# A change to a kernel

A Trainium2 kernel in raw Bass. Each change is traced through the code before it is run; then its result is given, and at the end why.

## The inputs

The reference program's inputs, by name, type and shape:

~~~text
L0_attn_x: float32 [4, 1024, 128]
L0_attn_ln1_w: float32 [128]
L0_attn_ln2_w: float32 [128]
L0_attn_w_in: float32 [256, 128]
L0_attn_w_gate: float32 [256, 128]
L0_attn_a_param: float32 [256]
L0_attn_w_a: float32 [256, 256]
L0_attn_w_out: float32 [128, 256]
L0_attn_w_mlp_gate: float32 [512, 128]
L0_attn_w_mlp_up: float32 [512, 128]
L0_attn_w_mlp_down: float32 [128, 512]
L0_ffn_gate_w: float32 [128, 8]
L0_ffn_Wg: float32 [8, 128, 352]
L0_ffn_Wu: float32 [8, 128, 352]
L0_ffn_Wd: float32 [8, 352, 128]
L0_ffn_Sg: float32 [128, 176]
L0_ffn_Su: float32 [128, 176]
L0_ffn_Sd: float32 [176, 128]
~~~

## The kernel

This version passes the check below. Parts that the changes do not touch are left out, as marked.

~~~python
from contextlib import ExitStack
import concourse.bass as bass
from concourse import mybir
F32 = mybir.dt.float32
F32R = mybir.dt.float32r
I32 = mybir.dt.int32
ALU = mybir.AluOpType
ACT = mybir.ActivationFunctionType
AX = mybir.AxisListType
P = 128
def gated_recurrent_moe_kernel(
    nc: bass.Bass,
# ... lines 13 to 31 left out
):
    BATCH, T, H = x.shape
    REC = w_in.shape[0]
    INTER = w_mlp_gate.shape[0]
    E, _, I = Wg.shape
    IS = Sg.shape[1]
    TOK = BATCH * T
    NT = TOK // P
    BT = 4
    BLK = BT * P
    NB = TOK // BLK
    RC = REC // P
    IC = INTER // P
# ... lines 45 to 52 left out
    ROOM = 2 * NT * E + TILES * E + NT * (P + 6)
# ... lines 54 to 56 left out
    slots = nc.dram_tensor("slots", (SLOTS, P), F32, kind="Internal").ap()
    moved = nc.dram_tensor("moved", (SLOTS, P), F32, kind="Internal").ap()
    with ExitStack() as ctx:
        def sb(name, shape, dt=F32):
            return ctx.enter_context(nc.sbuf_tensor(name, shape, dt))
        def sem(name):
            return ctx.enter_context(nc.semaphore(name))
        pair = [ctx.enter_context(nc.psum_tensor(f"pair{i}", [P, 2, 512], F32)) for i in range(3)]
        turned = ctx.enter_context(nc.psum_tensor("turned", [P, 512], F32))
        bytok = ctx.enter_context(nc.psum_tensor("bytok", [P, 512], F32))
        xn = sb("xn", [P, NT, P])
        ident = sb("ident", [P, P])
# ... lines 69 to 72 left out
        raw_router = sb("raw_router", [P, E])
        ln1 = sb("ln1", [P, 1])
        ln2 = sb("ln2", [P, 1])
        ap_sb = sb("ap_sb", [P, RC])
        ap_half = sb("ap_half", [P, RC])
        NREC = 3 * RC
        w_hi = sb("w_hi", [P, NREC + 2 * IC, P], F32R)
        w_lo = sb("w_lo", [P, NREC + 2 * IC, P], F32R)
        wout_t = sb("wout_t", [P, RC, P])
        wdown_t = sb("wdown_t", [P, IC, P])
# ... lines 83 to 89 stand in the diff
        mv = sb("mv", [P, NT, 2])
        std = sb("std", [P, NT])
        rstd = sb("rstd", [P, NT])
        msq = sb("msq", [P, NT])
        rms1 = sb("rms1", [P, NT])
        r1 = sb("r1", [P, NT])
        part_hi = sb("part_hi", [P, BLK], F32R)
        part_lo = sb("part_lo", [P, BLK], F32R)
# ... lines 98 to 108 left out
        tiles = sb("tiles", [P, E])
# ... lines 110 to 115 left out
        h_tok = sb("h_tok", [P, BT, P])
        hT_hi = sb("hT_hi", [P, BLK], F32R)
        hT_lo = sb("hT_lo", [P, BLK], F32R)
# ... lines 119 to 127 left out
        decay = sb("decay", [P, RC, BLK])
        state = sb("state", [P, RC, BLK])
# ... lines 130 to 137 left out
        ssq = sb("ssq", [P, BT])
        rms2 = sb("rms2", [P, BT])
        r2 = sb("r2", [P, BT])
        h2_tok = sb("h2_tok", [P, BT, P])
# ... lines 142 to 147 stand in the diff
        actT = rec_room[:, 0 : 2 * EC * P].rearrange("p (k d) -> p k d", k=2)
        silu_e = rec_room[:, 2 * RC * BLK : 2 * RC * BLK + 2 * I].rearrange("p (k d) -> p k d", k=2)
        y_tile = state[:, :, :].rearrange("p a b -> p (a b)")[:, 0 : 4 * P].rearrange("p (k d) -> p k d", d=P)
        act_e = sb("act_e", [P, 2, EC * P])
# ... lines 152 to 156 left out
        def carve(base, at, shape):
            size = 1
            for n in shape[1:]:
                size *= n
            flat = base[:, at[0] : at[0] + size]
            at[0] += size
            assert at[0] <= base.shape[1]
            if len(shape) == 2:
                return flat
            if len(shape) == 3:
                return flat.rearrange("p (a b) -> p a b", b=shape[2])
            assert len(shape) == 5
            return flat.rearrange("p (a b c d) -> p a b c d", b=shape[2], c=shape[3], d=shape[4])
        rec_raw = [0]
        raw_rec = carve(rec_room, rec_raw, [P, 2 * RC, P])
        raw_a = carve(rec_room, rec_raw, [P, RC, REC])
        raw_out = carve(rec_room, rec_raw, [P, REC])
        raw_down = carve(rec_room, rec_raw, [P, INTER])
        wa_t = carve(rec_room, rec_raw, [P, RC, REC])
        act_raw = [0]
        raw_mlp = carve(act_room, act_raw, [P, 2 * IC, P])
        raw_shared = carve(act_room, act_raw, [P, 2, SC * P])
        scaled = carve(act_room, act_raw, [P, NREC + 2 * IC, P])
        room = sb("room", [P, ROOM])
        early = [0]
        rank_of = carve(room, early, [P, NT, E])
        tile_no = carve(room, early, [P, TILES, E])
        restart = carve(room, early, [P, E, NT])
# ... lines 185 to 191 stand in the diff
        scratch = carve(room, routing, [P, NT, E])
        chosen = carve(room, routing, [P, E, NT])
        ranked = carve(room, routing, [P, 2, E * NT])
        ranks = ranked[:, 0, :].rearrange("p (e t) -> p e t", t=NT)
        count = ranked[:, 1, :].rearrange("p (e t) -> p e t", t=NT)
        steps = carve(room, routing, [P, E, NT])
        offset = carve(room, routing, [P, E, NT])
        slot = carve(room, routing, [P, E, NT])
        passed = carve(room, routing, [P, TILES, E])
# ... lines 201 to 206 stand in the diff
        up_loaded = sem("up_loaded")
        down_loaded = sem("down_loaded")
        zeroed = sem("zeroed")
# ... lines 210 to 216 left out
        rms1_done = sem("rms1_done")
        xn_done = sem("xn_done")
        ranks_taken = sem("ranks_taken")
        normal_done = sem("normal_done")
        x_tok_done = sem("x_tok_done")
        rstd_done = sem("rstd_done")
        wT_done = sem("wT_done")
        wT_taken = sem("wT_taken")
        waT_done = sem("waT_done")
        scaled_done = sem("scaled_done")
# ... lines 227 to 233 stand in the diff
        feed_done = sem("feed_done")
        scan_done = sem("scan_done")
        carry_done = sem("carry_done")
        r2_done = sem("r2_done")
        half_done = sem("half_done")
        product_done = sem("product_done")
        last_product_done = sem("last_product_done")
# ... lines 241 to 246 stand in the diff
        logits_taken = sem("logits_taken")
        route_step = sem("route_step")
        gap_done = sem("gap_done")
# ... lines 250 to 255 left out
        h_done = sem("h_done")
        hT_done = sem("hT_done")
        hT_hi_done = sem("hT_hi_done")
# ... lines 259 to 295 left out
        gathered = [sem(f"gathered{f}") for f in range(NB)]
# ... lines 297 to 301 left out
        GROUPS = [(0, 2 * RC), (2 * RC, NREC), (NREC, NREC + IC), (NREC + IC, NREC + 2 * IC)]
        PAIRS = 3 + SC + IC
        assert PAIRS % 3 == 0
# ... lines 305 to 328 stand in the diff
            sp.dma_start(sd_sb[:, 0, :], Sd[0:P, :]).then_inc(shared_loaded, 16)
            sp.dma_start(sd_sb[0 : IS - P, 1, :], Sd[P:IS, :]).then_inc(shared_loaded, 16)
            sp.dma_start(raw_up[:, :, 0:I], Wg.rearrange("e h i -> h e i")).then_inc(up_loaded, 16)
            sp.dma_start(raw_up[:, :, I:], Wu.rearrange("e h i -> h e i")).then_inc(up_loaded, 16)
# ... lines 333 to 337 left out
            sp.wait_ge(zeros_ready, 1)
            flat = slots.rearrange("(p n) d -> p (n d)", p=P)
            for c in range(0, SLOTS, ZW):
                n = min(ZW, SLOTS - c)
                sp.dma_start(flat[:, c : c + n], zeros[:, 0:n]).then_inc(zeroed, 16)
            sp.wait_ge(experts_known, 1)
            sp.dma_start(x_back[:, :, :], xt).then_inc(x_again, 16)
            def load_tile(i, j):
                sp.dma_start(x_tile[:, j % 4, :], slots[bass.ds((i * 4 + j) * P, P), :]).then_inc(
                    tile_loaded[j % 4], 16
                )
            def store_tile(i, j):
                sp.wait_ge(e_out_done, i * 4 + (j + 4))
                sp.dma_start(moved[bass.ds((i * 4 + j) * P, P), :], y_tile[:, j % 4, :]).then_inc(
                    tile_stored[j % 4], 16
                )
            sp.wait_ge(scattered, 16 * 2 * NT)
            sp.wait_ge(sh_out_done, HALF)
            for j in range(4):
                load_tile(0, j)
            for j in range(4):
                sp.wait_ge(eT_done, j + 1)
                load_tile(1, j)
            with sp.Fori(2, TILES // 4) as i:
                for j in range(4):
                    sp.wait_ge(eT_done, i * 4 + (j - 3))
                    load_tile(i, j)
                    store_tile(i - 2, j)
            for t in range(TILES - TILES % 4, TILES):
                sp.wait_ge(eT_done, t - 3)
# ... lines 368 to 370 left out
            def store(f):
                sp.wait_ge(gated_done, f + 1)
                sp.dma_start(ot[:, bass.ds(f * BT, BT), :], got[0][:, bass.ds(f * BT, BT), :]).then_inc(out_stored, 16)
            with sp.Fori(0, NB) as f:
                store(f)
            sp.wait_ge(out_stored, 16 * NB)
        @block.gpsimd
        def _(pool):
            pool.memset(zeros[:, :], 0.0).then_inc(zeros_ready, 1)
            pool.memset(ident[:, :], 0.0).then_inc(const_step, 1)
# ... lines 381 to 403 left out
            pool.memset(keep[:, 1 : NB : 2], 1.0).then_inc(consts_ready, 1)
            def weight_lo(n):
                c0, c1 = GROUPS[n]
                pool.wait_ge(w_hi_done, n + 1)
                pool.tensor_tensor(w_lo[:, c0:c1, :], scaled[:, c0:c1, :], w_hi[:, c0:c1, :].bitcast(F32),
# ... lines 409 to 425 stand in the diff
                    up_weight_lo(i * 2 + (j - 2))
            pool.wait_ge(shared_split, 1)
            pool.tensor_tensor(sh_lo[:, :, :], raw_shared[:, :, :], sh_hi[:, :, :].bitcast(F32),
                               ALU.subtract).then_inc(shared_split, 1)
            weight_lo(2)
            weight_lo(3)
# ... lines 432 to 435 left out
            pool.wait_ge(xn_done, NB)
# ... lines 437 to 449 left out
            def finish(f):
# ... lines 451 to 453 left out
                pool.tensor_tensor(got[0][:, rows, :], got[1][:, rows, :], s_tok[:, rows, :], ALU.mult).then_inc(
# ... lines 455 to 457 left out
                pool.tensor_tensor(got[0][:, rows, :], got[0][:, rows, :], x_back[:, rows, :], ALU.add).then_inc(
# ... lines 459 to 466 left out
            for f in range(NB - 3, NB - 1):
                finish(f)
        @block.tensor
        def _(pe):
            def split_product(dst, c_hi, c_lo, m_hi, m_lo):
# ... lines 472 to 532 stand in the diff
                    last = pe.transpose(turned[:, k * P : (k + 1) * P], h_tok[:, k, :], ident[:, :])
                last.then_inc(hT_done, 1)
            def rec_pair(n, b=None):
                first_chunk = (2 * RC, 0, RC)[n]
                if b is not None:
                    pe.wait_ge(mlp_act_done, b * IC + (n + 2 - IC))
# ... lines 539 to 542 left out
            def project(b):
# ... lines 544 to 546 left out
                for c in range(RC):
                    for k in range(BT):
                        last = pe.matmul(bytok[:, k * P : (k + 1) * P], y[:, c, k * P : (k + 1) * P], wout_t[:, c, :],
                                         start=(c == 0 and k == 0), stop=(c == RC - 1), skip_group_check=True)
                last.then_inc(proj_done, 1)
            def turn_block_x(b):
                pe.wait_ge(x_tok_done, b + 1)
                for k in range(BT):
# ... lines 555 to 561 stand in the diff
                        last = split_product(pair[c][:, g, :], sh_hi[:, g, c * P : (c + 1) * P],
                                             sh_lo[:, g, c * P : (c + 1) * P], part_hi[:, :], part_lo[:, :])
                    last.then_inc(pair_done, 1)
            def turn_h2(b):
                pe.wait_ge(h2_done, b + 1)
                for k in range(BT):
# ... lines 568 to 578 left out
            def mlp_up(b, ahead):
                pe.wait_ge(h2_lo_done, b + 1)
                for j in range(IC):
# ... lines 582 to 585 left out
                    if j == IC - 1:
                        pe.wait_ge(mlp_act_done, b * IC + 1)
# ... lines 588 to 592 left out
            def mlp_down(b, alone=False):
                if alone:
                    pe.wait_ge(shared_done, b + 1)
                else:
                    pe.wait_ge(mid_done, b + 2)
                    pe.wait_ge(mlp_act_done, b * IC + IC)
                for j in range(IC):
                    if alone:
                        pe.wait_ge(mlp_act_done, b * IC + j + 1)
# ... lines 602 to 606 left out
            def run_block(b, ahead=2, before=1):
# ... lines 608 to 616 left out
                if not before:
                    pe.wait_ge(shared_split, 2)
                    pe.wait_ge(w_lo_done, 4)
                shared_up(b, ahead)
                if before:
                    mlp_down(b - 1)
# ... lines 623 to 641 stand in the diff
                run_block(b)
            def e_turn(i, j):
                pe.wait_ge(tile_loaded[j % 4], i * 16 + (j // 4 + 1) * 16)
                pe.transpose(turned[:, 0:P], x_tile[:, j % 4, :], ident[:, :]).then_inc(eT_done, 1)
# ... lines 646 to 649 left out
            def e_up(i, j, turn_next=True):
# ... lines 651 to 655 left out
                for g in range(2):
                    dst = pair[j % 2][:, g, 0:I]
                    hi = hi_flat[:, bass.ds(e * (2 * I) + g * I, I)]
                    lo = lo_flat[:, bass.ds(e * (2 * I) + g * I, I)]
# ... lines 660 to 705 left out
            mlp_down(NB - 1, alone=True)
        @block.scalar
        def _(act):
            def root_of_variance(n):
                act.wait_ge(stats_done, n + 1)
                half = slice(n * NT // 2, (n + 1) * NT // 2)
# ... lines 712 to 724 stand in the diff
            def up_weight_hi(e):
                act.activation(up_hi[:, bass.ds(e, 1), :], raw_up[:, bass.ds(e, 1), :], ACT.Copy).then_inc(
                    up_hi_done, 1
                )
# ... lines 729 to 735 stand in the diff
            act.wait_ge(wT_done, 1)
            act.wait_ge(small_loaded, 16 * (3 + RC))
# ... lines 738 to 762 stand in the diff
                    last = act.activation(t_decay[:, c, :], pair[0][:, c, :], ACT.Tanh, bias=ap_half[:, c : c + 1],
                                          scale=0.5)
                last.then_inc(t_decay_done, 1)
            def rec_square(b):
                act.wait_ge(decay_done, b + 1)
                act.activation(square[:, :, :], decay[:, :, :], ACT.Square).then_inc(square_done, 1)
            def rec_x_in(q):
                act.wait_ge(pair_done, q + 2)
                act.activation(x_in[:, :, :], pair[1][:, :, :], ACT.Copy).then_inc(x_in_done, 1)
            def rec_gate(q):
                act.wait_ge(pair_done, q + 3)
                act.activation(t_gate[:, :, :], pair[2][:, :, :], ACT.Tanh, scale=0.5).then_inc(t_gate_done, 1)
            def rec_root(b):
                act.wait_ge(rest_done, b + 1)
                act.activation(root[:, :, :], rest[:, :, :], ACT.Sqrt, bias=tiny[:, 2:3]).then_inc(root_done, 1)
            def mid_squares(b):
                act.wait_ge(mid_done, b + 1)
                for k in range(BT):
                    act.activation(squares[:, k, :], s_tok[:, b * BT + k, :], ACT.Square,
                                   accum_out=ssq[:, k : k + 1]).then_inc(ssq_done, 1)
            def mid_root(b):
# ... lines 784 to 790 stand in the diff
                if n >= 2 + SC:
                    act.wait_ge(mlp_act_done, b * IC + (n - 2 - SC + 1))
                elif n >= 2:
                    act.wait_ge(sh_act_done, b * SC + (n - 2 + 1))
                act.activation(silu_b[:, n % 2, :], pair[n % 3][:, 0, :], ACT.Silu).then_inc(silu_done, 1)
            def run_block(b, ahead=2):
# ... lines 797 to 811 left out
                act.activation(h2_hi[:, :], turned[:, :], ACT.Copy).then_inc(h2_hi_done, 1)
# ... lines 813 to 815 left out
                act.activation(shared[:, bass.ds(b * BT, BT), :].rearrange("p t d -> p (t d)"), bytok[:, :],
                               ACT.Copy).then_inc(shared_done, 1)
                for n in range(SC, SC + IC):
                    take_silu(b, n, q + 3 * min(ahead, 1) + n)
                    if n == SC + 1 and ahead > 1:
                        h_hi(b + 2)
            def silu_final(f):
# ... lines 823 to 842 stand in the diff
            with act.Fori(1, HALF) as b:
                run_block(b)
            def e_hi(i, j):
                act.wait_ge(eT_done, i * 4 + (j + 1))
                act.activation(xe_hi[:, j % 2, :], turned[:, 0:P], ACT.Copy).then_inc(e_hi_done, 1)
            def e_silu(i, j):
# ... lines 849 to 851 left out
                act.activation(silu_e[:, j % 2, :], pair[j % 2][:, 0, 0:I], ACT.Silu).then_inc(e_silu_done, 1)
            def e_copy(i, j):
                act.wait_ge(e_actT_done, i * 4 + (j + 1))
                act.activation(actT[:, j % 2, :], pair[2][:, 0, 0 : EC * P], ACT.Copy).then_inc(e_copy_done, 1)
# ... lines 856 to 889 left out
        def _(dve):
            def flat(ap):
                return ap.rearrange("p a b -> p (a b)")
# ... lines 893 to 897 left out
            for n in range(4):
                dve.wait_ge(x_loaded[n], 16)
                for t in range(n * QT, (n + 1) * QT):
                    dve.bn_stats(st6[:, t, :], x_sb[:, t, :]).then_inc(stats_step, 1)
# ... lines 902 to 907 left out
            dve.reciprocal(rstd[:, :], std[:, :]).then_inc(rstd_done, 1)
            dve.wait_ge(rstd_done, 1)
            dve.tensor_tensor(msq[:, :], mv[:, :, 1], rstd[:, :], ALU.mult).then_inc(rstd_done, 1)
            dve.wait_ge(rstd_done, 2)
# ... lines 912 to 945 stand in the diff
                    last = dve.tensor_scalar(h_tok[:, k, :], xn[:, t, :], r1[:, bass.ds(t, 1)], None, ALU.mult)
                last.then_inc(h_done, 1)
            def h_lo(b):
                dve.wait_ge(hT_hi_done, b + 1)
                dve.tensor_tensor(hT_lo[:, :], turned[:, :], hT_hi[:, :].bitcast(F32), ALU.subtract).then_inc(
                    hT_lo_done, 1
                )
            def make_decay(b):
                dve.wait_ge(t_decay_done, b + 1)
                dve.tensor_scalar(decay[:, :, :], t_decay[:, :, :], 0.5, 0.5, ALU.mult, ALU.add).then_inc(decay_done, 1)
            def make_rest(b):
                dve.wait_ge(square_done, b + 1)
                dve.tensor_scalar(rest[:, :, :], square[:, :, :], -1.0, 1.0, ALU.mult, ALU.add).then_inc(rest_done, 1)
            def make_feed(b):
                dve.wait_ge(x_in_done, b + 1)
                dve.wait_ge(root_done, b + 1)
                dve.tensor_tensor(feed[:, :, :], root[:, :, :], x_in[:, :, :], ALU.mult).then_inc(feed_done, 1)
            def scan(b):
                dve.wait_ge(feed_done, b + 1)
                dve.wait_ge(carry_done, b + 1)
                for c in range(RC):
                    dve.tensor_tensor_scan(state[:, c, :], decay[:, c, :], feed[:, c, :], carry[:, c : c + 1],
                                           ALU.mult, ALU.add).then_inc(scan_done, 1)
            def make_y(b):
                dve.wait_ge(t_gate_done, b + 1)
                dve.wait_ge(scan_done, b * RC + RC)
                dve.tensor_scalar(carry[:, :], state[:, :, BLK - 1], keep[:, bass.ds(b + 1, 1)], None,
                                  ALU.mult).then_inc(carry_done, 1)
                dve.scalar_tensor_tensor(out=flat(y[:, :, :]), in0=flat(t_gate[:, :, :]), scalar=1.0,
                                         in1=flat(state[:, :, :]), op0=ALU.add, op1=ALU.mult).then_inc(y_done, 1)
            def tokens(ap, b):
                return ap[:, bass.ds(b * BT, BT), :].rearrange("p t d -> p (t d)")
            def middle(b):
                dve.wait_ge(proj_done, b + 1)
                dve.tensor_tensor(tokens(s_tok, b), bytok[:, :], tokens(xn, b), ALU.add).then_inc(mid_done, 1)
            def make_h2(b):
                dve.wait_ge(rms2_done, b + 1)
                dve.reciprocal(r2[:, :], rms2[:, :]).then_inc(r2_done, 1)
# ... lines 984 to 987 left out
            def make_h2_lo(b):
                dve.wait_ge(h2_hi_done, b + 1)
                dve.tensor_tensor(h2_lo[:, :], turned[:, :], h2_hi[:, :].bitcast(F32), ALU.subtract).then_inc(
                    h2_lo_done, 1
                )
            def shared_act(b, c):
                dve.wait_ge(silu_done, b * (SC + IC) + (c + 1))
                dve.tensor_tensor(sh_act[:, c, :], silu_b[:, c % 2, :], pair[c][:, 1, :], ALU.mult).then_inc(
                    sh_act_done, 1
                )
            def mlp_product(b, j):
                n = SC + j
                dve.wait_ge(silu_done, b * (SC + IC) + (n + 1))
                dve.tensor_tensor(mlp_act[:, j, :], silu_b[:, n % 2, :], pair[n % 3][:, 1, :], ALU.mult).then_inc(
                    mlp_act_done, 1
                )
            def make_s(b):
                dve.wait_ge(mlp_out_done, b + 1)
                dve.tensor_tensor(tokens(s_tok, b), bytok[:, :], tokens(s_tok, b), ALU.add).then_inc(s_done, 1)
            step = [0]
            def done(ins):
                step[0] += 1
                ins.then_inc(route_step, 1)
                dve.wait_ge(route_step, step[0])
            def best_of(values, top, one_hot):
                done(dve.tensor_reduce(top, values, AX.X, ALU.max))
                done(dve.tensor_tensor(scratch[:, :, :], values, each(top), ALU.is_equal))
# ... lines 1015 to 1027 stand in the diff
                dve.tensor_tensor(gap[:, :], m2[:, :], m1[:, :], ALU.subtract).then_inc(gap_done, 1)
            def shares():
                dve.wait_ge(egap_done, 1)
                done(dve.tensor_scalar(esum[:, :], egap[:, :], 1.0, None, ALU.add))
                done(dve.reciprocal(p1[:, :], esum[:, :]))
                done(dve.tensor_tensor(p2[:, :], egap[:, :], p1[:, :], ALU.mult))
            def place():
# ... lines 1035 to 1045 left out
                for c, one_hot in enumerate((first, second)):
                    done(dve.tensor_tensor(scratch[:, :, :], one_hot[:, :, :],
                                           slot[:, :, :].rearrange("p e t -> p t e"), ALU.mult))
                    done(dve.tensor_reduce(slot_f[:, c, :], scratch[:, :, :], AX.X, ALU.add))
                dve.tensor_copy(slot_i[:, :, :], slot_f[:, :, :]).then_inc(slots_known, 1)
                done(dve.tensor_tensor(passed[:, :, :], tile_no[:, :, :],
                                       tiles_to[:, :].unsqueeze(1).to_broadcast([P, TILES, E]), ALU.is_ge))
                done(dve.tensor_reduce(expert_f[:, :], passed[:, :, :], AX.X, ALU.add))
# ... lines 1054 to 1059 stand in the diff
                    at = bass.ds(f * BT + t, 1)
                    dve.scalar_tensor_tensor(out=got[0][:, at, :], in0=got[0][:, at, :], scalar=p1[:, at],
                                             in1=shared[:, at, :], op0=ALU.mult, op1=ALU.add).then_inc(half_done, 1)
                for t in range(BT):
                    at = bass.ds(f * BT + t, 1)
                    dve.wait_ge(half_done, f * BT + (t + 1))
# ... lines 1066 to 1068 left out
            def run_block(b, ahead=2, before=1, between=None, sums=()):
                dve.tensor_copy(h_tok[:, :, :], xn[:, bass.ds(b * BT, BT), :]).then_inc(x_tok_done, 1)
                middle(b)
                if between:
# ... lines 1073 to 1079 stand in the diff
                    add_experts(f)
                make_h2(b)
                if ahead:
                    make_feed(b + 1)
# ... lines 1084 to 1100 left out
                for j in range(2, IC):
                    mlp_product(b, j)
            dve.memset(carry[:, :], 0.0).then_inc(carry_done, 1)
            dve.engine_nop().then_inc(s_done, 1)
# ... lines 1105 to 1125 stand in the diff
            run_block(0, before=0, between=place)
            with dve.Fori(1, HALF) as b:
                run_block(b)
            def e_lo(i, j):
                dve.wait_ge(e_hi_done, i * 4 + (j + 1))
                dve.tensor_tensor(xe_lo[:, j % 2, :], turned[:, 0:P], xe_hi[:, j % 2, :].bitcast(F32),
                                  ALU.subtract).then_inc(e_lo_done, 1)
            def e_act(i, j):
# ... lines 1134 to 1136 left out
                dve.tensor_tensor(act_e[:, j % 2, 0:I], silu_e[:, j % 2, :], pair[j % 2][:, 1, 0:I],
                                  ALU.mult).then_inc(e_act_done, 1)
            def e_out(i, j):
# ... lines 1140 to 1142 left out
                dve.tensor_copy(y_tile[:, j % 4, :], pair[2][:, 1, 0:P]).then_inc(e_out_done, 1)
# ... lines 1144 to 1166 left out
            def finish_last(f):
# ... lines 1168 to 1170 left out
                dve.tensor_tensor(got[0][:, rows, :], got[1][:, rows, :], s_tok[:, rows, :], ALU.mult).then_inc(
# ... lines 1172 to 1176 left out
                dve.tensor_tensor(got[0][:, rows, :], got[0][:, rows, :], x_back[:, rows, :], ALU.add).then_inc(
# ... lines 1178 to 1212 left out
~~~

## The check

Each version is built for the chip and then run in the instruction-level simulator with its race detector on. The run must end, and the outputs must be finite and agree with the reference within bounds. A version can fail by a data race, a semaphore race, a deadlock, NaN or inf, wrong values, a read of memory that it has not written, or a refusal by the build. The simulator fills memory that was never written with NaN and refuses most reads of bytes that still belong to an earlier tile.

## Change 1, to the kernel above

~~~diff
--- before.py
+++ after.py
@@ -83,7 +83,6 @@
         sh_hi = sb("sh_hi", [P, 2, SC * P], F32R)
         sh_lo = sb("sh_lo", [P, 2, SC * P], F32R)
         sd_sb = sb("sd_sb", [P, SC, P])
-        rt_w = sb("rt_w", [P, 2 * E], F32R)
         up_hi = sb("up_hi", [P, E, 2 * I], F32R)
         up_lo = sb("up_lo", [P, E, 2 * I], F32R)
         wd_sb = sb("wd_sb", [P, E, EC * P])
@@ -142,6 +141,8 @@
         squares = h2_tok
         h2_hi = sb("h2_hi", [P, BLK], F32R)
         h2_lo = sb("h2_lo", [P, BLK], F32R)
+        xn_now = (h2_tok, state[:, 0, :].rearrange("p (t d) -> p t d", d=P))
+        xT = (decay[:, 0, :], decay[:, 1, :])
         x_tile = sh_act[:, :, :].rearrange("p a b -> p (a b)")[:, 0 : 4 * P].rearrange("p (k d) -> p k d", d=P)
         xe_hi = part_hi[:, 0 : 2 * P].rearrange("p (k d) -> p k d", d=P)
         xe_lo = part_lo[:, 0 : 2 * P].rearrange("p (k d) -> p k d", d=P)
@@ -185,7 +186,6 @@
         st6 = carve(room, early, [P, NT, 6])
         routing = [early[0]]
         x_sb = carve(room, early, [P, NT, P])
-        lg = carve(room, routing, [P, NT, 2 * E])
         logit = carve(room, routing, [P, NT, E])
         first = carve(room, routing, [P, NT, E])
         second = carve(room, routing, [P, NT, E])
@@ -201,6 +201,7 @@
         x_back = room[:, 0 : NT * P].rearrange("p (t d) -> p t d", d=P)
         x_loaded = [sem(f"x_loaded{n}") for n in range(4)]
         rec_loaded = sem("rec_loaded")
+        out_loaded = sem("out_loaded")
         small_loaded = sem("small_loaded")
         mlp_loaded = sem("mlp_loaded")
         shared_loaded = sem("shared_loaded")
@@ -227,7 +228,6 @@
         w_hi_done = sem("w_hi_done")
         w_lo_done = sem("w_lo_done")
         shared_split = sem("shared_split")
-        router_split = sem("router_split")
         waT_taken = sem("waT_taken")
         tiny_ready = sem("tiny_ready")
         stats_step = sem("stats_step")
@@ -241,6 +241,8 @@
         up_hi_done = sem("up_hi_done")
         up_lo_done = sem("up_lo_done")
         xT_done = sem("xT_done")
+        router_xT_done = sem("router_xT_done")
+        router_xT_taken = sem("router_xT_taken")
         xT_hi_done = sem("xT_hi_done")
         xT_lo_done = sem("xT_lo_done")
         logits_done = sem("logits_done")
@@ -305,24 +307,28 @@
         block = ctx.enter_context(nc.Block())
         @block.sync
         def _(sp):
-            for n in range(4):
+            def load_quarter(n):
                 sp.dma_start(x_sb[:, n * QT : (n + 1) * QT, :], xt[:, n * QT : (n + 1) * QT, :]).then_inc(
                     x_loaded[n], 16
                 )
+            load_quarter(0)
+            load_quarter(1)
+            sp.dma_start(raw_a[:, :, :], w_a.rearrange("(c p) h -> p c h", p=P)).then_inc(rec_loaded, 16)
             sp.dma_start(raw_rec[:, 0:RC, :], w_in.rearrange("(c p) h -> p c h", p=P)).then_inc(rec_loaded, 16)
             sp.dma_start(raw_rec[:, RC:, :], w_gate.rearrange("(c p) h -> p c h", p=P)).then_inc(rec_loaded, 16)
-            sp.dma_start(raw_a[:, :, :], w_a.rearrange("(c p) h -> p c h", p=P)).then_inc(rec_loaded, 16)
-            sp.dma_start(raw_out[:, :], w_out).then_inc(rec_loaded, 16)
-            sp.dma_start(raw_down[:, :], w_mlp_down).then_inc(rec_loaded, 16)
-            sp.dma_start(raw_mlp[:, 0:IC, :], w_mlp_gate.rearrange("(c p) h -> p c h", p=P)).then_inc(mlp_loaded, 16)
-            sp.dma_start(raw_mlp[:, IC:, :], w_mlp_up.rearrange("(c p) h -> p c h", p=P)).then_inc(mlp_loaded, 16)
-            sp.dma_start(raw_router[:, :], gate_w).then_inc(small_loaded, 16)
             sp.dma_start(ln1[:, :], ln1_w.rearrange("(p o) -> p o", o=1)).then_inc(small_loaded, 16)
             sp.dma_start(ln2[:, :], ln2_w.rearrange("(p o) -> p o", o=1)).then_inc(small_loaded, 16)
             for c in range(RC):
                 sp.dma_start(ap_sb[:, c : c + 1], a_param[c * P : (c + 1) * P].rearrange("(p o) -> p o", o=1)).then_inc(
                     small_loaded, 16
                 )
+            sp.dma_start(raw_router[:, :], gate_w).then_inc(small_loaded, 16)
+            load_quarter(2)
+            load_quarter(3)
+            sp.dma_start(raw_out[:, :], w_out).then_inc(out_loaded, 16)
+            sp.dma_start(raw_down[:, :], w_mlp_down).then_inc(out_loaded, 16)
+            sp.dma_start(raw_mlp[:, 0:IC, :], w_mlp_gate.rearrange("(c p) h -> p c h", p=P)).then_inc(mlp_loaded, 16)
+            sp.dma_start(raw_mlp[:, IC:, :], w_mlp_up.rearrange("(c p) h -> p c h", p=P)).then_inc(mlp_loaded, 16)
             sp.wait_ge(pads_ready, 3)
             sp.dma_start(raw_shared[:, 0, 0:IS], Sg).then_inc(shared_loaded, 16)
             sp.dma_start(raw_shared[:, 1, 0:IS], Su).then_inc(shared_loaded, 16)
@@ -409,17 +415,17 @@
                                    ALU.subtract).then_inc(w_lo_done, 1)
             def keep_xn(i, j):
                 pool.wait_ge(normal_done, i * 2 + (j + 1))
-                pool.tensor_copy(xn[:, bass.ds((i * 2 + j) * BT, BT), :], (h_tok, h2_tok)[j % 2][:, :, :]).then_inc(
+                pool.tensor_copy(xn[:, bass.ds((i * 2 + j) * BT, BT), :], xn_now[j % 2][:, :, :]).then_inc(
                     xn_done, 1
                 )
             def up_weight_lo(e):
                 pool.wait_ge(up_hi_done, e + 1)
                 pool.tensor_tensor(up_lo[:, bass.ds(e, 1), :], raw_up[:, bass.ds(e, 1), :],
                                    up_hi[:, bass.ds(e, 1), :].bitcast(F32), ALU.subtract).then_inc(up_lo_done, 1)
+            keep_xn(0, 0)
             weight_lo(0)
-            keep_xn(0, 0)
+            weight_lo(1)
             keep_xn(0, 1)
-            weight_lo(1)
             with pool.Fori(0, NB // 2 - 1) as i:
                 for j in range(2, 4):
                     keep_xn(i, j)
@@ -472,61 +478,45 @@
                 pe.matmul(dst, c_hi, m_hi, start=True, stop=False)
                 pe.matmul(dst, c_lo, m_hi, start=False, stop=False)
                 return pe.matmul(dst, c_hi, m_lo, start=False, stop=True)
+            banks = [pair[0][:, 0, :], pair[0][:, 1, :], pair[1][:, 0, :], pair[1][:, 1, :]]
+            def turn_weights(bank, tiles):
+                for c, tile in enumerate(tiles):
+                    last = pe.transpose(bank[:, c * P : (c + 1) * P], tile, ident[:, :])
+                return last
+            def columns(ap, count):
+                return [ap[:, c * P : (c + 1) * P] for c in range(count)]
             pe.wait_ge(consts_ready, 1)
-            pe.wait_ge(rec_loaded, 16 * 5)
-            banks = [pair[0][:, 0, :], pair[0][:, 1, :], pair[1][:, 0, :], pair[1][:, 1, :]]
-            for c in range(RC):
-                for j in range(RC):
-                    last = pe.transpose(pair[2][:, 0, (j * RC + c) * P : (j * RC + c + 1) * P],
-                                        raw_a[:, c, j * P : (j + 1) * P], ident[:, :])
-            last.then_inc(waT_done, 1)
-            for c in range(2 * RC):
-                last = pe.transpose(banks[0][:, c * P : (c + 1) * P], raw_rec[:, c, :], ident[:, :])
-            last.then_inc(wT_done, 1)
-            for c in range(RC):
-                last = pe.transpose(banks[1][:, c * P : (c + 1) * P], raw_out[:, c * P : (c + 1) * P], ident[:, :])
-            last.then_inc(wT_done, 1)
-            for c in range(IC):
-                last = pe.transpose(banks[2][:, c * P : (c + 1) * P], raw_down[:, c * P : (c + 1) * P], ident[:, :])
-            last.then_inc(wT_done, 1)
-            pe.wait_ge(mlp_loaded, 32)
+            pe.wait_ge(rec_loaded, 16 * 3)
+            turn_weights(turned, [raw_a[:, c, j * P : (j + 1) * P] for j in range(RC) for c in range(RC)]).then_inc(
+                waT_done, 1
+            )
+            turn_weights(banks[0], [raw_rec[:, c, :] for c in range(2 * RC)]).then_inc(wT_done, 1)
             pe.wait_ge(waT_taken, 1)
-            for c in range(IC):
-                last = pe.transpose(pair[2][:, 0, c * P : (c + 1) * P], raw_mlp[:, c, :], ident[:, :])
-            last.then_inc(wT_done, 1)
             for j in range(RC):
                 last = pe.matmul(banks[3][:, 0:REC], raw_rec[:, j, :], wa_t[:, j, :], start=(j == 0), stop=(j == RC - 1))
             last.then_inc(wT_done, 1)
+            pe.wait_ge(out_loaded, 32)
+            turn_weights(banks[1], columns(raw_out, RC)).then_inc(wT_done, 1)
+            turn_weights(banks[2], columns(raw_down, IC)).then_inc(wT_done, 1)
+            pe.wait_ge(mlp_loaded, 32)
+            turn_weights(turned, [raw_mlp[:, c, :] for c in range(IC)]).then_inc(wT_done, 1)
             pe.wait_ge(wT_taken, 1)
-            for c in range(IC):
-                last = pe.transpose(banks[0][:, c * P : (c + 1) * P], raw_mlp[:, IC + c, :], ident[:, :])
-            last.then_inc(wT_done, 1)
+            turn_weights(banks[0], [raw_mlp[:, IC + c, :] for c in range(IC)]).then_inc(wT_done, 1)
+            router_banks = (bytok, pair[2][:, 0, :])
+            logits_ps = pair[2][:, 1, 0 : NT * E].rearrange("p (t e) -> p t e", e=E)
             def turn_x(i, j):
                 pe.wait_ge(normal_done, i * 2 + (j + 1))
                 if not (isinstance(i, int) and i * 2 + j < 2):
-                    pe.wait_ge(xT_lo_done, i * 2 + (j - 1))
+                    pe.wait_ge(router_xT_taken, i * 2 + (j - 1))
                 for k in range(BT):
-                    last = pe.transpose((turned, bytok)[j % 2][:, k * P : (k + 1) * P],
-                                        (h_tok, h2_tok)[j % 2][:, k, :], ident[:, :])
-                last.then_inc(xT_done, 1)
-            logits_ps = pair[2][:, 1, :].rearrange("p (t e) -> p t e", e=2 * E)
+                    last = pe.transpose(router_banks[j % 2][:, k * P : (k + 1) * P], xn_now[j % 2][:, k, :], ident[:, :])
+                last.then_inc(router_xT_done, 1)
             def logits(i, j):
-                pe.wait_ge(xT_lo_done, i * 2 + (j + 1))
-                hi, lo = ((part_hi, part_lo), (hT_hi, hT_lo))[j % 2]
+                pe.wait_ge(router_xT_taken, i * 2 + (j + 1))
                 for k in range(BT):
-                    dst = logits_ps[:, (i * 2 + j) * BT + k, :]
-                    pe.matmul(dst, hi[:, k * P : (k + 1) * P], rt_w[:, :], start=True, stop=False)
-                    last = pe.matmul(dst, lo[:, k * P : (k + 1) * P], rt_w[:, :], start=False, stop=True)
+                    last = pe.matmul(logits_ps[:, (i * 2 + j) * BT + k, :], xT[j % 2][:, k * P : (k + 1) * P],
+                                     raw_router[:, :], start=True, stop=True)
                 last.then_inc(logits_done, 1)
-            pe.wait_ge(router_split, 2)
-            turn_x(0, 0)
-            turn_x(0, 1)
-            with pe.Fori(0, NB // 2 - 1) as i:
-                for j in range(2):
-                    logits(i, j)
-                    turn_x(i, j + 2)
-            logits(0, NB - 2)
-            logits(0, NB - 1)
             def turn_h(b):
                 pe.wait_ge(h_done, b + 1)
                 for k in range(BT):
@@ -555,7 +545,7 @@
                     last = pe.transpose(turned[:, k * P : (k + 1) * P], h_tok[:, k, :], ident[:, :])
                 last.then_inc(xT_done, 1)
             def shared_up(b, ahead):
-                pe.wait_ge(xT_lo_done, b + (NB + 1))
+                pe.wait_ge(xT_lo_done, b + 1)
                 for c in range(SC):
                     pe.wait_ge((t_decay_done, x_in_done)[c], b + 1 + min(ahead, 1))
                     for g in range(2):
@@ -623,19 +613,27 @@
                 turn_h2(b)
                 shared_down(b)
                 mlp_up(b, ahead)
-            pe.wait_ge(w_lo_done, 2)
+            turn_x(0, 0)
             pe.wait_ge(scaled_done, 2)
             turn_h(0)
+            turn_x(0, 1)
+            pe.wait_ge(w_lo_done, 2)
             pe.wait_ge(hT_lo_done, 1)
             rec_pair(0)
             rec_pair(1)
+            with pe.Fori(0, NB // 2 - 1) as i:
+                for j in range(2):
+                    logits(i, j)
+                    turn_x(i, j + 2)
+            logits(0, NB - 2)
+            logits(0, NB - 1)
             pe.wait_ge(logits_taken, 1)
             rec_pair(2)
+            turn_h(1)
             every = chosen[:, :, :].rearrange("p e t -> p (e t)")
             pe.wait_ge(chosen_done, 1)
             pe.matmul(bytok[:, 0 : E * NT], below[:, :], every, start=True, stop=True)
             pe.matmul(bytok[:, E * NT : 2 * E * NT], ones[:, :], every, start=True, stop=True).then_inc(ranks_done, 1)
-            turn_h(1)
             pe.wait_ge(ranks_taken, 1)
             run_block(0, before=0)
             with pe.Fori(1, HALF) as b:
@@ -712,13 +710,14 @@
                 act.activation(std[:, half], mv[:, half, 1], ACT.Sqrt, bias=tiny[:, 0:1]).then_inc(std_done, 1)
             def take(dst, src, scale=1.0):
                 return act.activation(dst.rearrange("p a b -> p (a b)"), src, ACT.Copy, scale=scale)
-            def x_hi(i, j):
-                act.wait_ge(xT_done, i * 2 + (j + 1))
+            def take_x(i, j):
+                act.wait_ge(router_xT_done, i * 2 + (j + 1))
                 if not (isinstance(i, int) and i * 2 + j < 2):
                     act.wait_ge(logits_done, i * 2 + (j - 1))
-                act.activation((part_hi, hT_hi)[j % 2][:, :], (turned, bytok)[j % 2][:, :], ACT.Copy).then_inc(
-                    xT_hi_done, 1
-                )
+                act.activation(xT[j % 2], (bytok[:, :], pair[2][:, 0, :])[j % 2], ACT.Copy).then_inc(router_xT_taken, 1)
+            def h_hi(b):
+                act.wait_ge(hT_done, b + 1)
+                act.activation(hT_hi[:, :], turned[:, :], ACT.Copy).then_inc(hT_hi_done, 1)
             def weight_hi(n):
                 c0, c1 = GROUPS[n]
                 act.activation(w_hi[:, c0:c1, :], scaled[:, c0:c1, :], ACT.Copy).then_inc(w_hi_done, 1)
@@ -729,7 +728,7 @@
             act.wait_ge(tiny_ready, 3)
             root_of_variance(0)
             act.wait_ge(waT_done, 1)
-            take(wa_t[:, :, :], pair[2][:, 0, 0 : RC * REC]).then_inc(waT_taken, 1)
+            take(wa_t[:, :, :], turned[:, :]).then_inc(waT_taken, 1)
             root_of_variance(1)
             act.wait_ge(msq_done, 1)
             act.activation(rms1[:, :], msq[:, :], ACT.Sqrt, bias=tiny[:, 1:2]).then_inc(rms1_done, 1)
@@ -738,25 +737,24 @@
             take(scaled[:, 0 : 2 * RC, :], pair[0][:, 0, :], ln1[:, 0:1]).then_inc(wT_taken, 1)
             act.wait_ge(wT_taken, 1)
             weight_hi(0)
-            x_hi(0, 0)
+            act.wait_ge(wT_done, 2)
+            take(scaled[:, 2 * RC : NREC, :], pair[1][:, 1, 0:REC], ln1[:, 0:1]).then_inc(wT_taken, 1)
+            act.wait_ge(wT_taken, 2)
+            weight_hi(1)
+            take_x(0, 0)
             act.wait_ge(wT_done, 5)
-            take(scaled[:, 2 * RC : NREC, :], pair[1][:, 1, 0:REC], ln1[:, 0:1]).then_inc(wT_taken, 1)
+            take(scaled[:, NREC : NREC + IC, :], turned[:, :], ln2[:, 0:1]).then_inc(scaled_done, 1)
             take(wout_t[:, :, :], pair[0][:, 1, 0:REC], 0.5).then_inc(wT_taken, 1)
-            x_hi(0, 1)
             take(wdown_t[:, :, :], pair[1][:, 0, :]).then_inc(wT_taken, 1)
-            take(scaled[:, NREC : NREC + IC, :], pair[2][:, 0, :], ln2[:, 0:1]).then_inc(scaled_done, 1)
-            act.wait_ge(wT_taken, 4)
-            weight_hi(1)
             act.wait_ge(wT_done, 6)
             take(scaled[:, NREC + IC :, :], pair[0][:, 0, :], ln2[:, 0:1]).then_inc(scaled_done, 1)
+            h_hi(0)
+            take_x(0, 1)
             act.wait_ge(up_loaded, 32)
             with act.Fori(0, NB // 2 - 1) as i:
                 for j in range(2, 4):
-                    x_hi(i, j)
+                    take_x(i, j)
                     up_weight_hi(i * 2 + (j - 2))
-            def h_hi(b):
-                act.wait_ge(hT_done, b + 1)
-                act.activation(hT_hi[:, :], turned[:, :], ACT.Copy).then_inc(hT_hi_done, 1)
             def rec_decay(b, q):
                 act.wait_ge(pair_done, q + 1)
                 for c in range(RC):
@@ -784,7 +782,7 @@
                 act.wait_ge(ssq_done, b * BT + BT)
                 act.activation(rms2[:, :], ssq[:, :], ACT.Sqrt, bias=tiny[:, 1:2], scale=1.0 / H).then_inc(rms2_done, 1)
             def block_x_hi(b):
-                act.wait_ge(xT_done, b + (NB + 1))
+                act.wait_ge(xT_done, b + 1)
                 act.activation(part_hi[:, :], turned[:, :], ACT.Copy).then_inc(xT_hi_done, 1)
             def take_silu(b, n, q):
                 act.wait_ge(pair_done, q + 1)
@@ -823,20 +821,19 @@
                 act.wait_ge(summed, f + 1)
                 rows = got[1][:, bass.ds(f * BT, BT), :]
                 act.activation(rows, rows, ACT.Silu).then_inc(silu_f_done, 1)
-            h_hi(0)
+            rec_decay(0, 0)
+            rec_x_in(0)
             act.wait_ge(shared_loaded, 64)
             act.activation(sh_hi[:, :, :], raw_shared[:, :, :], ACT.Copy).then_inc(shared_split, 1)
+            rec_square(0)
+            rec_gate(0)
+            rec_root(0)
+            h_hi(1)
             act.wait_ge(scaled_done, 2)
             weight_hi(2)
-            rec_decay(0, 0)
-            rec_x_in(0)
             weight_hi(3)
-            rec_gate(0)
-            rec_square(0)
             act.wait_ge(gap_done, 1)
             act.activation(egap[:, :], gap[:, :], ACT.Exp).then_inc(egap_done, 1)
-            rec_root(0)
-            h_hi(1)
             for e in range(NB - 2, E):
                 up_weight_hi(e)
             run_block(0)
@@ -912,34 +909,22 @@
             dve.tensor_tensor(msq[:, :], msq[:, :], rstd[:, :], ALU.mult).then_inc(msq_done, 1)
             dve.wait_ge(small_loaded, 16 * (3 + RC))
             dve.tensor_scalar(ap_half[:, :], ap_sb[:, :], 0.5, None, ALU.mult)
-            dve.tensor_copy(rt_w[:, 0:E], raw_router[:, :]).then_inc(router_split, 1)
-            dve.wait_ge(router_split, 1)
-            dve.tensor_tensor(rt_w[:, E:], raw_router[:, :], rt_w[:, 0:E].bitcast(F32), ALU.subtract).then_inc(
-                router_split, 1
-            )
+            dve.wait_ge(rms1_done, 1)
+            dve.reciprocal(r1[:, :], rms1[:, :]).then_inc(rstd_done, 1)
             def normalise(i, j):
                 if not (isinstance(i, int) and i * 2 + j < 2):
                     dve.wait_ge(xn_done, i * 2 + (j - 1))
+                    dve.wait_ge(router_xT_done, i * 2 + (j - 1))
                 for k in range(BT):
                     t = (i * 2 + j) * BT + k
-                    last = dve.tensor_scalar((h_tok, h2_tok)[j % 2][:, k, :], x_sb[:, t, :], mv[:, t, 0:1],
+                    last = dve.tensor_scalar(xn_now[j % 2][:, k, :], x_sb[:, t, :], mv[:, t, 0:1],
                                              rstd[:, bass.ds(t, 1)], ALU.subtract, ALU.mult)
                 last.then_inc(normal_done, 1)
-            def x_lo(n, j=0):
-                dve.wait_ge(xT_hi_done, n + 1)
-                hi, lo = ((part_hi, part_lo), (hT_hi, hT_lo))[j % 2]
-                dve.tensor_tensor(lo[:, :], (turned, bytok)[j % 2][:, :], hi[:, :].bitcast(F32),
-                                  ALU.subtract).then_inc(xT_lo_done, 1)
-            normalise(0, 0)
-            normalise(0, 1)
-            with dve.Fori(0, NB // 2 - 1) as i:
-                for j in range(2):
-                    x_lo(i * 2 + j, j)
-                    normalise(i, j + 2)
-            x_lo(NB - 2, 0)
-            x_lo(NB - 1, 1)
-            dve.wait_ge(rms1_done, 1)
-            dve.reciprocal(r1[:, :], rms1[:, :]).then_inc(rstd_done, 1)
+            def x_lo(b):
+                dve.wait_ge(xT_hi_done, b + 1)
+                dve.tensor_tensor(part_lo[:, :], turned[:, :], part_hi[:, :].bitcast(F32), ALU.subtract).then_inc(
+                    xT_lo_done, 1
+                )
             def make_h(b):
                 for k in range(BT):
                     t = b * BT + k
@@ -1015,13 +1000,13 @@
                 done(dve.tensor_tensor(scratch[:, :, :], scratch[:, :, :], rank_of[:, :, :], ALU.mult))
                 done(dve.tensor_reduce(best[:, :], scratch[:, :, :], AX.X, ALU.max))
                 done(dve.tensor_tensor(one_hot, scratch[:, :, :], each(best[:, :]), ALU.is_equal))
-            def choose():
-                dve.tensor_copy(flat(lg[:, :, :]), pair[2][:, 1, :]).then_inc(logits_taken, 1)
+            def choose_first():
+                dve.tensor_copy(flat(logit[:, :, :]), pair[2][:, 1, 0 : NT * E]).then_inc(logits_taken, 1)
                 dve.wait_ge(logits_taken, 1)
-                done(dve.tensor_tensor(logit[:, :, :], lg[:, :, 0:E], lg[:, :, E:], ALU.add))
                 best_of(logit[:, :, :], m1[:, :], first[:, :, :])
                 done(dve.scalar_tensor_tensor(out=logit[:, :, :], in0=first[:, :, :], scalar=-BIG, in1=logit[:, :, :],
                                               op0=ALU.mult, op1=ALU.add))
+            def choose_second():
                 best_of(logit[:, :, :], m2[:, :], second[:, :, :])
                 dve.tensor_tensor(chosen[:, :, :].rearrange("p e t -> p t e"), first[:, :, :], second[:, :, :],
                                   ALU.add).then_inc(chosen_done, 1)
@@ -1054,6 +1039,7 @@
                 dve.tensor_scalar(expert_i[:, :], expert_f[:, :], float(E - 1), None, ALU.min).then_inc(
                     experts_known, 1
                 )
+                shares()
             def add_experts(f):
                 dve.wait_ge(gathered[f], 16 * 2 * BT)
                 for t in range(BT):
@@ -1073,7 +1059,7 @@
                     between()
                 if ahead:
                     make_decay(b + 1)
-                x_lo(b + NB)
+                x_lo(b)
                 if ahead:
                     make_rest(b + 1)
                 for f in sums[:1]:
@@ -1105,21 +1091,29 @@
             dve.engine_nop().then_inc(e_out_done, 3)
             dve.engine_nop().then_inc(e_act_done, 1)
             dve.engine_nop().then_inc(e_copy_done, 2)
+            normalise(0, 0)
             dve.wait_ge(rstd_done, 3)
+            dve.wait_ge(normal_done, 1)
+            for k in range(BT):
+                last = dve.tensor_scalar(h_tok[:, k, :], xn_now[0][:, k, :], r1[:, k : k + 1], None, ALU.mult)
+            last.then_inc(h_done, 1)
+            normalise(0, 1)
+            h_lo(0)
+            with dve.Fori(0, NB // 2 - 1) as i:
+                for j in range(2, 4):
+                    normalise(i, j)
+            dve.wait_ge(logits_done, NB)
+            make_decay(0)
             dve.wait_ge(xn_done, NB)
-            make_h(0)
-            h_lo(0)
+            make_h(1)
             dve.wait_ge(consts_ready, 6)
-            dve.wait_ge(logits_done, NB)
-            choose()
-            make_decay(0)
+            choose_first()
+            make_rest(0)
+            choose_second()
+            make_feed(0)
+            scan(0)
             dve.wait_ge(ranks_done, 1)
             dve.tensor_copy(flat(ranked[:, :, :]), bytok[:, :]).then_inc(ranks_taken, 1)
-            make_rest(0)
-            make_h(1)
-            shares()
-            make_feed(0)
-            scan(0)
             make_y(0)
             h_lo(1)
             dve.wait_ge(ranks_taken, 1)
~~~

### Trace

1. Hunks in order.
- `rt_w` is dropped. `xn_now` (h2_tok, state chunk 0) and `xT` (decay chunks 0 and 1) are added as views.
- `lg` leaves the `routing` carve; `out_loaded`, `router_xT_done` and `router_xT_taken` are added; `router_split` goes.
- SP reorders loads; raw_out and raw_down count on `out_loaded`.
- Pool reads `xn_now` and reorders keep_xn and weight_lo.
- PE turns raw_a and the MLP gate through `turned`, router x through bytok and pair[2] bank 0, and places logits in pair[2] bank 1, E wide, in fp32. The logits loop moves behind rec_pair(0) and rec_pair(1); turn_h(1) moves ahead of the ranks.
- ACT gets take_x, h_hi earlier, weight_hi(2) and (3) later, and loses `wait_ge(wT_taken, 4)`.
- DVE builds h from `xn_now[0]`, splits choose, moves shares into place, and drops the NB offsets.

2. Loads. PE waits `rec_loaded, 16 * 3`: raw_a and two raw_rec loads, exactly three. raw_out and raw_down are covered by `out_loaded, 32`. small_loaded still totals 3 + RC transfers. Does PE read `raw_router` unguarded? PE has no wait on small_loaded, but `logits` waits router_xT_taken. ACT increments that in take_x, after its own `wait_ge(small_loaded, 16 * (3 + RC))`, so the chain covers the DMA.

3. Weight turning. From wa_t and `turned[:, :]` being 512 wide, RC*REC = 512, so RC is 2. The list `for j in range(RC) for c in range(RC)` places (j, c) at j*RC+c, the old layout. wT_done runs: 1 raw_rec, 2 the wa product in banks[3], 3 raw_out, 4 raw_down, 5 gate in turned, 6 up in banks[0]. ACT waits 1, 2, 5, 6 before the matching takes.
Writing the gate into `turned` follows PE's `waT_taken, 1`; overwriting banks[0] follows `wT_taken, 1`. Both are ordered.

4. The removed `wT_taken, 4`. weight_hi(1) needs only scaled[2RC:NREC], guarded by `wT_taken, 2`. The wout and wdown takes raise it to 3 and 4 with no waiter. rec_pair then writes pair[0] and pair[1]: could it hit banks still being read? PE first waits `scaled_done, 2`, raised by a later ACT instruction than both takes; the Trainium skill's PSUM page describes ScalarE's queue as strict FIFO, and this kernel repeatedly signals only the last of a run of ACT instructions. The take from pair[1] bank 1 is also earlier. Closed.

5. The turned bank afterwards. turn_h(0) follows `scaled_done, 2`, whose first increment is the gate take from turned. h_hi(0) waits hT_done 1, h_lo(0) waits hT_hi_done 1. turn_h(1) comes behind PE's `hT_lo_done, 1`, so turned is free. It also follows rec_pair(2), so hT_hi is rewritten only once hT_done reaches 2, after the matmuls reading it; PE matmuls complete in program order.

6. Router pipeline, slots by n % 2.
- First trips: normalise(0,0) fills h2_tok, turn_x(0,0) fills bytok, take_x(0,0) fills decay chunk 0. n=1 uses state chunk 0, pair[2] bank 0 and decay chunk 1.
- i=0, j=2: normalise waits xn_done 1 and router_xT_done 1, so Pool's and PE's reads of h2_tok are finished. turn_x(0,2) waits normal_done 3 and router_xT_taken 1, so bytok was copied. take_x(0,2) waits router_xT_done 3 and logits_done 1, so decay chunk 0 was consumed.
- Middle i=1, j=3 (n=5): xn_done 4, router_xT_done 4, router_xT_taken 4, logits_done 4. These are the releases of n=3, the same slot.
- Last: logits(0, NB-1) waits router_xT_taken NB, and logits_done ends at NB.
The DVE read of xn_now[0] for h is covered before normalise(0,2) by h_lo(0)'s wait on hT_hi_done 1, which follows h_done 1 through turn_h(0) and h_hi(0), and it is behind `normal_done, 1` and `rstd_done, 3`; the three rstd_done increments are rstd, msq and r1.

7. Borrowed decay and state. make_decay(0) overwrites both xT slots after `logits_done, NB`. scan(0) overwrites state after that and after `xn_done, NB`, covering PE's transposes and Pool's copies. No printed code uses decay or state earlier. The allocations at 119 to 137 are partly left out; the declarations of decay and state themselves are plain tensors.

8. Bank and operand legality. Logits write pair[2] bank 1 while ACT reads bank 0 or bytok: different banks. Each logits matmul is `start=True, stop=True`, so clearing bits harms no open sum. Operands are fp32 [P,128] and fp32 [P,E], both SBUF. rec_pair(2) writes pair[2] only after `logits_taken, 1`; take_x's last read of bank 0 precedes the last logits. The ranks matmul in bytok follows the last take from bytok for the same reason.

9. Does the start deadlock? DVE: normalise(0,0), h 0, normalise(0,1), h_lo(0). ACT: take_x(0,0), MLP takes, h_hi(0), take_x(0,1). PE: turn_x(0,0), scaled_done 2, turn_h(0), turn_x(0,1), w_lo_done 2. Pool: keep_xn(0,0), weight_lo(0), weight_lo(1), keep_xn(0,1). Each wait is met by an instruction not behind it: normalise(0,1) precedes h_lo(0) while PE's turn_x(0,1) precedes its wait on hT_lo_done, and weight_hi(1) precedes take_x(0,0).
In the loop, Pool's up_weight_lo(n-2) follows ACT's up_weight_hi(n-2) after take_x(n); that take needs PE logits(n-2), ready by then.

10. The later join. ACT rec_square waits decay_done 1, which DVE sends after logits_done NB. rec_gate waits pair_done 3, which needs logits_taken from choose_first, issued before DVE blocks in make_rest. make_rest needs square_done, which ACT sends before rec_gate. make_feed needs rec_root, reached after rec_gate. h_hi(1) needs turn_h(1), now before PE's chosen_done wait. ACT's gap_done comes from choose_second. No cycle.

11. Routing memory. logit overlays x_sb, but DVE's last normalise is covered by `dve.wait_ge(logits_done, NB)`, since the last logits follow normal_done NB. shares now runs after experts_known, when SP may load x_back over room. Does it touch room? The carve list from rank_of to passed contains none of egap, esum, p1 or p2, so the load does not meet it; their exact declarations are left out. route_step counts are made in trace order, which is execution order, and p1 is ready before add_experts.

12. Counters without NB: turn_block_x is now the sole xT_done source, block_x_hi the sole xT_hi_done one and x_lo the sole xT_lo_done one; each waits b+1. weight_hi(2) and (3) read `scaled` later; Pool's reads of it in weight_lo(2) and (3) were never ordered against the first rec stages, and PE's `w_lo_done, 4` still gates shared_up. h_tok is rewritten in run_block(0) only after h_lo(1), hence after turn_h(1).

13. Forecast. No fault was found. The riskiest access is take_x into decay with make_decay following, closed by `dve.wait_ge(logits_done, NB)`; the state loan is closed by that wait together with `dve.wait_ge(xn_done, NB)`. The remaining risk is in left-out aliases. The version should pass.

Verdict before the run: it passes the check (chance of passing: 84 in 100).

### Result

The version passed the check.

## Why change 1 passed

A near version failed with a data race:

~~~text
RaceCondition: Single-core race (core 0)
WRITE(state) without proper synchronization with prior op READ(state) which is PE instruction #33, but this WRITE is only synchronized with PE instructions through #32.
Prior Instruction I-842 :  PE Matmult wait:S[normal_done]>=2 out=[dt.float32@pair2_set:[[1024, 128], [1, 128]]] in=[dt.float32@ident_set:[[128, 128], [1, 128]], dt.float32@state_set:[[1024, 128], [1, 128]]] start_tensor_calc=True stop_tensor_calc=True is_transpose=True tile_size=(128, 128) tile_position=(0, 0) 
[cut]
~~~

From that version to this one:

~~~diff
--- before.py
+++ after.py
@@ -915,4 +915,5 @@
                 if not (isinstance(i, int) and i * 2 + j < 2):
                     dve.wait_ge(xn_done, i * 2 + (j - 1))
+                    dve.wait_ge(router_xT_done, i * 2 + (j - 1))
                 for k in range(BT):
                     t = (i * 2 + j) * BT + k
~~~

The weakest place is the reuse of `xn_now`: `normalise` rewrites `h2_tok` and `state[:, 0, :]` while two engines read them, Pool in `keep_xn` and PE in `turn_x`. Before the change, `x_lo` stood between rounds on the DVE and waited `xT_hi_done`, which follows the transposes. That `x_lo` is gone, so `xn_done` alone would cover only Pool.

`dve.wait_ge(router_xT_done, i * 2 + (j - 1))` restores the PE half. For n=3 it waits for 2, the increment on the last transpose of `turn_x(0, 1)`.

The near version lacks exactly this line. Its message names a PE transpose of `state` that waited `normal_done` >= 2, so it belongs to `turn_x(0, 1)`. The write is not identified; likely it is `normalise(0, 3)`. The count "through #32" fits that: `h_lo(0)` follows `turn_h(0)`, which PE issues just before `turn_x(0, 1)`. This also covers `turn_x(0, 0)`, so the rewrite of `h2_tok` at n=2 was already ordered.

The rule comes from the message and code: a rewrite must be ordered behind every reader, on each engine.

The trace in hindsight. The forecast was right. Step 6 decided it: at n=2 it takes both `xn_done` 1 and `router_xT_done` 1, and at n=5 the value 4 for each, which recount correctly. Step 13 names the `decay` loan as riskiest and closes the `state` loan with `logits_done, NB` and `xn_done, NB`, which concern `scan(0)`; the near run broke inside the `normalise` loop, which step 6 had closed. Step 11 rested on left-out declarations of `p1`, `esum` and `egap`, steps 7 and 12 on left-out uses of `decay`, `state` and `act_room`. The pass settles those doubts for the simulator; a chip run is not run.

To carry over. When a change removes a step from a double-buffered loop, list every engine that reads the rewritten slot and check that the writer still waits for each one, since the removed step may have carried one of those orders.
